# A change to a kernel

A Trainium2 kernel in raw Bass. Each change is traced through the code before it is run; then its result is given, and at the end why.

## The inputs

From the reference program:

~~~python
kernel_name = 'mk_gnn_ffn_d1_gnn_r8_2a9615'
~~~

The reference program's inputs, by name, type and shape:

~~~text
x: float32 [1250, 1024]
src: int32 [20000]
dst: int32 [20000]
edge_type_8: int32 [20000]
L0_gnn_weight: float32 [8, 1024, 1024]
L0_gnn_root: float32 [1024, 1024]
L0_gnn_bias: float32 [1024]
L0_gnn_w_gate: float32 [2048, 1024]
L0_gnn_b_gate: float32 [1024]
L0_ffn_weight: float32 [1024, 1024]
L0_ffn_gamma: float32 [1024]
L0_ffn_beta: float32 [1024]
~~~

## The kernel

This version passes the check below. Parts that the changes do not touch are left out, as marked.

~~~python
import contextlib
from contextlib import ExitStack
import concourse.bass as bass
from concourse import mybir
F32, F32R = mybir.dt.float32, mybir.dt.float32r
F16, BF16, I32 = mybir.dt.float16, mybir.dt.bfloat16, mybir.dt.int32
ALU = mybir.AluOpType
ACT = mybir.ActivationFunctionType
AX = mybir.AxisListType
P = 128
N, D, R, E = 1250, 1024, 8, 20000
TP = 125
NT = N // TP
KT = D // P
H = 512
NH = D // H
EC = E // TP
PAIRS = (E + NT * (2 * P - 1)) // (2 * P)
CH = 2 * PAIRS
AHEAD = 4
GS = 2 * AHEAD
CHX = CH + GS
STG = 4
NB = 5
LN_EPS = 1e-5
MAGIC = 1.5 * 2.0 ** 23
assert PAIRS % AHEAD == 0 and EC % NB == 0
def build(nc, x, src, dst, etype, wall, bias, bgate, wffn, gamma, beta, out):
    ctx = ExitStack()
    with ctx:
        def sb(name, shape, dt):
            return ctx.enter_context(nc.sbuf_tensor(name, shape, dt))
        def sem(name):
            return ctx.enter_context(nc.semaphore(name))
        y_dram = [nc.dram_tensor(f"y_dram{j}", [R * N, H], F32, kind="Internal").ap() for j in range(NH)]
        rz_dram = nc.dram_tensor("rz_dram", [2 * NH * N, H], F32, kind="Internal").ap()
        agg_dram = nc.dram_tensor("agg_dram", [N, H], F32, kind="Internal").ap()
        inv_dram = nc.dram_tensor("inv_dram", [P * NT * R, 1], F32, kind="Internal").ap()
        tern_dram = nc.dram_tensor("tern_dram", [KT * P, D], BF16, kind="Internal").ap()
        y2_dram = nc.dram_tensor("y2_dram", [N, D], F32, kind="Internal").ap()
        xn_dram = nc.dram_tensor("xn_dram", [N, D], F32, kind="Internal").ap()
# ... lines 42 to 47 left out
        gath = sb("gath", [P, 6, H], F32)
# ... lines 49 to 61 left out
        mv = sb("mv", [P, NT, 2], F32)
        stats = sb("stats", [P, 2, 6], F32)
        sm = sb("sm", [P, 64], F32)
        amax = sb("amax", [P, NT], F32)
        def bank(name):
            return ctx.enter_context(nc.psum_tensor(name, [P, H], F32))
# ... lines 68 to 71 left out
        fb = yb + ab
        gb = [yb, ab]
        mb = ab + [perm_b, cnt_b]
        MB = len(mb)
        big = agg[:, :, :].rearrange("p t c -> p (t c)")
        gbig = gath[:, :, :].rearrange("p s c -> p (s c)")
        T = [big[:, i * D:(i + 1) * D] for i in range(5)]
        G = [gbig[:, i * D:(i + 1) * D] for i in range(3)]
        EV = evict[:, :, :].rearrange("p s c -> p (s c)")
# ... lines 81 to 86 left out
        xl_ready = sem("xl_ready")
        tr_ready = sem("tr_ready")
        tr_hi = sem("tr_hi")
        tr_lo = sem("tr_lo")
# ... lines 91 to 105 left out
        w_hi_done = sem("w_hi_done")
        w_lo_done = sem("w_lo_done")
        y_ready = sem("y_ready")
        y_free = sem("y_free")
        y_stored = [sem("y_stored0"), sem("y_stored1")]
        oh_ready = sem("oh_ready")
        oh_used = sem("oh_used")
        eq_ready = sem("eq_ready")
        idx_ready = sem("idx_ready")
        s_inv = sem("s_inv")
        scratch_free = sem("scratch_free")
        agg_set = sem("agg_set")
        agg_out = sem("agg_out")
        icopy = sem("icopy")
        icopy_seen = sem("icopy_seen")
        g_landed = [sem(f"g_landed{i}") for i in range(GS)]
        gw_landed = [sem(f"gw_landed{i}") for i in range(GS)]
        msg_hi_done = sem("msg_hi_done")
        msg_lo_done = sem("msg_lo_done")
        agg_mm = sem("agg_mm")
        agg_added = sem("agg_added")
        root_added = sem("root_added")
        ul_in = sem("ul_in")
        ur_out = sem("ur_out")
        w_kept = sem("w_kept")
        u_summed = sem("u_summed")
        a_in = [sem("a_in0"), sem("a_in1")]
        x_in = [sem("x_in0"), sem("x_in1")]
        z_in = [sem("z_in0"), sem("z_in1")]
        y2_out = [sem("y2_out0"), sem("y2_out1")]
        xn_out = [sem("xn_out0"), sem("xn_out1")]
        s_nm = sem("s_nm")
        th_done = sem("th_done")
        xl2_ready = sem("xl2_ready")
        base_ready = sem("base_ready")
        s_bc = sem("s_bc")
        gate_ready = [sem("gate_ready0"), sem("gate_ready1")]
        gate_taken = sem("gate_taken")
        y2_ready = sem("y2_ready")
        n_ready = sem("n_ready")
        xn_ready = sem("xn_ready")
# ... lines 147 to 170 left out
        OHW = NB * (P + 2 * CH + CH + TP + 3 + NT * R)
        def batch_slot(s):
            at, res = s * OHW, []
            for w in (P, 2 * CH, CH, TP + 3, NT * R):
                res.append(big16[:, at:at + NB * w].rearrange("p (c w) -> p c w", c=NB))
                at += NB * w
            return res
# ... lines 178 to 181 left out
        WS = w_stage[:, :, :].rearrange("p s c -> p (s c)")
        A = [G[0], G[1]]
        Xx = [G[2], T[0]]
        Rr = [T[1], T[2]]
        Zz = [T[3], T[4]]
        Xn = [WS[:, 0:D], WS[:, D:2 * D]]
        Xe = [Xn[0], Xn[1], Xx[0]]
        Ze = [Zz[0], Zz[1], Xx[1]]
        E_ORDER = [NT - 2, NT - 1] + list(range(NT - 2))
        exb, evb = extra[:, :].bitcast(BF16), EV.bitcast(BF16)
        Qb = [exb[:, 0:D], exb[:, D:2 * D], exb[:, 2 * D:3 * D]]
        qT = [q[:, 0:KT * TP].rearrange("p (k n) -> p k n", k=KT) for q in (exb[:, 3 * D:4 * D], evb[:, 0:D])]
        XA = T + G + [X0, X1]
        TR_BEFORE = [(0, 1), (2,), (3, 4), (5, 6, 7), (8, 9)] + [()] * 5
        LN_GROUPS = ((0, 3), (3, NT))
# ... lines 197 to 206 left out
        rows = lambda ap, t: ap[t * TP:(t + 1) * TP, :]
        rz_v = rz_dram.rearrange("(u n) c -> n u c", u=2 * NH)
        f = lambda ap: ap.bitcast(F32)
        pairs_b1 = [0] + [2 if m % 4 == 3 and m < 32 else 1 for m in range(1, 4 * NT - 3)] + [0] * 3
        pairs_c1 = [0] * 2 + [2, 3] * (NT - 1)
        pairs_c2 = [3, 2] * (NT - 2) + [3] + [0] * 3
        assert 2 * sum(pairs_b1) == PAIRS and sum(pairs_c1) + sum(pairs_c2) == PAIRS
        LOOPS = (
# ... lines 215 to 219 left out
        ROOT_R = 17
        def stored(u):
            return (u - 1 if isinstance(u, int) and u > ROOT_R else u) * NT
        def loop(eng, iters):
            return eng.Fori(0, iters) if iters > 1 else contextlib.nullcontext(0)
        def sorts(n, s, m):
            return n == 2 and s * NT + m < EC // NB // 2
        block = ctx.enter_context(nc.Block())
        def with_pairs(n, s, m):
            pairs = LOOPS[n][3]
            if pairs is None:
                return []
            at = sum(pairs[:s * NT + m])
            return range(at, at + pairs[s * NT + m])
        def before(n):
            return sum(lp[1] * sum(lp[3]) for lp in LOOPS[:n] if lp[3] and lp[4] == LOOPS[n][4])
        def lo_half(dve, n0, t):
            for h in range(2):
                dve.wait_ge(tr_hi, n0 + h + 1)
                dst3 = (xt_lo[:, 4 * h:4 * h + 4, t * TP:(t + 1) * TP])
                hi3 = f(xt_hi[:, 4 * h:4 * h + 4, t * TP:(t + 1) * TP])
                dve.tensor_tensor(dst3, tb[h][:, 0:4 * TP].rearrange("p (k n) -> p k n", k=4), hi3,
                                  ALU.subtract).then_inc(tr_lo, 1)
        @block.sync
        def _(sp):
            def load_w(g, k):
                sp.dma_start(w_stage[:, k % STG, :], wall[g * P:(g + 1) * P, :]).then_inc(w_landed[k % STG], 16)
# ... lines 247 to 250 left out
            for t in range(3, NT):
                sp.dma_start(XA[t][0:TP, :], rows(x, t)).then_inc(s_x[t], 16)
                if t < 3 + KT - STG:
                    k = t - 3 + STG
                    sp.wait_ge(w_lo_done, k - STG + 1)
                    load_w(k, k)
            for n, (first, iters, units, _, half) in enumerate(LOOPS):
                table, t0 = ((y_dram[0], 0), (y_dram[1], 8), (rz_dram, 16))[0 if first < 8 else 1 if first < 16 else 2]
                with loop(sp, iters) as i:
                    for s in range(units):
                        u = i * units + (first + s)
                        for m in range(NT):
                            if m < KT:
                                sp.wait_ge(w_lo_done, u * KT + (KT + m - STG + 1))
                                sp.dma_start(w_stage[:, m % STG, :], wall[bass.ds(u * (KT * P) + (KT + m) * P, P), :]
                                             ).then_inc(w_landed[m % STG], 16)
# ... lines 267 to 276 left out
                                for t in range(2):
                                    sp.dma_start(U_left[t][0:TP, :], rz_dram[t * TP:(t + 1) * TP, :]).then_inc(ul_in, 16)
                            if (n, s, m) == (5, 1, 8):
                                sp.wait_ge(agg_added, 2 * PAIRS + MB)
                                sp.dma_start(rz_dram[N:2 * N, :].rearrange("(t p) c -> p t c", p=TP), agg[0:TP, :, :]
                                             ).then_inc(ur_out, 16)
                            if n == 1 and s == 1 and m < KT:
                                sp.wait_ge(tern_c, m + 1)
                                sp.dma_start(tern_dram[m * P:(m + 1) * P, :], tern_out[m % 2]
                                             ).then_inc(tern_st[m % 2], 16)
            for k in range(KT):
                sp.wait_ge(w_lo_done, 21 * KT + k - STG + 1)
                load_w(21 * KT + k, k)
            def load_u(t):
                sp.dma_start(A[t % 2][0:TP, :].rearrange("p (u c) -> p u c", u=2), rz_v[t * TP:(t + 1) * TP, 0:2, :]
                             ).then_inc(a_in[t % 2], 16)
            sp.wait_ge(ur_out, 16)
            for t in range(NT + 2):
                s = t % 2
                if t < NT:
                    if t >= 2:
                        sp.wait_ge(base_ready, t - 1)
                        load_u(t)
                        sp.wait_ge(y2_ready, t - 1)
                    elif t == 1:
                        sp.wait_ge(th_done, 2)
                        sp.wait_ge(tr_ready, 2 * NT + 4)
                    sp.dma_start(Xx[s][0:TP, :], rows(x, t)).then_inc(x_in[s], 16)
                if 2 <= t < NT:
                    sp.wait_ge(y2_ready, t - 1)
                    sp.dma_start(rows(y2_dram, t - 2), Zz[s][0:TP, :]).then_inc(y2_out[s], 16)
                    sp.wait_ge(y2_out[s], 16 * (t // 2))
                    sp.wait_ge(n_ready, t - 1)
                if t < NT:
                    sp.dma_start(Zz[s][0:TP, :].rearrange("p (u c) -> p u c", u=2), rz_v[t * TP:(t + 1) * TP, 2:4, :]
                                 ).then_inc(z_in[s], 16)
                if 2 <= t < NT:
                    sp.wait_ge(xn_ready, t - 1)
                    sp.dma_start(rows(xn_dram, t - 2), Xn[s][0:TP, :]).then_inc(xn_out[s], 16)
            def load_y(v):
                if v >= 3:
                    sp.wait_ge(o_out[v % 3], 16 * (v // 3))
                sp.dma_start(Ze[v % 3][0:TP, :], rows(y2_dram, E_ORDER[v])).then_inc(ze_in[v % 3], 16)
            ternary = tern_dram.rearrange("(o p) c -> p o c", p=P)
            sp.wait_ge(base_ready, NT)
            sp.wait_ge(xl2_ready, NT)
            sp.dma_start(tern_w[1].rearrange("p o k c -> p o (k c)"), ternary[:, 4:8, :]).then_inc(s_tern, 16)
            sp.wait_ge(y2_ready, NT)
            for q in range(2):
                sp.wait_ge(y2_out[q], 16 * (NT // 2 - 1))
                sp.wait_ge(xn_out[q], 16 * (NT // 2 - 1))
            sp.dma_start(Xe[2][0:TP, :], rows(xn_dram, E_ORDER[2])).then_inc(xe_in[2], 16)
            sp.dma_start(tern_w[0].rearrange("p o k c -> p o (k c)"), ternary[:, 0:4, :]).then_inc(s_tern, 16)
            load_y(2)
            for v in range(NT):
                sp.wait_ge(f_done, 2 * (v + 1))
                sp.dma_start(rows(out, E_ORDER[v]), Ze[v % 3][0:TP, :]).then_inc(o_out[v % 3], 16)
                if v + 3 < NT:
                    load_y(v + 3)
            for q in range(3):
                sp.wait_ge(o_out[q], 16 * ((NT + 2 - q) // 3))
        @block.tensor
        def _(pe):
            def transpose_tile(src_tile, n0):
                for h in range(2):
                    if n0 + h >= 2:
                        pe.wait_ge(tr_lo, n0 + h - 1)
                    for q in range(4):
                        ins = pe.transpose(tb[h][:, q * TP:(q + 1) * TP],
                                           src_tile[0:TP, (4 * h + q) * P:(4 * h + q + 1) * P], ident[0:TP, 0:TP])
                    ins.then_inc(tr_ready, 1)
            def transpose_u(t):
                for h, part in enumerate((U_left[t][0:TP, :], agg[0:TP, t, :])):
                    pe.wait_ge(tr_lo, 2 * NT + 2 * t + h - 1)
                    for q in range(4):
                        ins = pe.transpose(tb[h][:, q * TP:(q + 1) * TP], part[:, q * P:(q + 1) * P], ident[0:TP, 0:TP])
                    ins.then_inc(tr_ready, 1)
            def ranks():
                w2 = 2 * EC
                pe.wait_ge(s_const, 7)
                pe.wait_ge(oh_tile, 1)
                for q in range(NT // 2):
                    for n, tri, m in ((2 * q, ones_b, P), (2 * q + 1, low_tri, TP)):
                        if n >= 2:
                            pe.wait_ge(rank_used, n - 1)
                        pe.matmul(ab[n % 2][0:m, 0:w2], tri[:, 0:m], oh_t[:, q * w2:(q + 1) * w2], start=True, stop=True
                                  ).then_inc(rank_ready, 1)
            def chunk(c, e, pair, b):
                pe.wait_ge(msg_lo_done, c + 1)
                if e == 0:
                    pe.wait_ge(agg_added, pair + 1)
                pe.matmul(mb[b][0:TP, :], onehot[:, e, 0:TP], msg_hi[:, e, :], start=e == 0, stop=False)
                pe.matmul(mb[b][0:TP, :], onehot[:, e, 0:TP], msg_lo[:, e, :], start=False, stop=e == 1
                          ).then_inc(agg_mm, 1)
            def sort_batch(b, s):
                ohl, rhs, _, ohlow, oh80 = batches[s]
                pe.wait_ge(oh_ready, b + 1)
                for c in range(NB):
                    end = c == NB - 1
                    pe.matmul(perm_b[:, 0:2 * CH], ohl[:, c, :], rhs[:, c, :], start=False, stop=end, skip_group_check=True)
                    ins = pe.matmul(cnt_b[0:TP, 0:NT * R], ohlow[:, c, 0:TP], oh80[:, c, :], start=False, stop=end,
                                    skip_group_check=True)
                ins.then_inc(oh_used, 1)
            def products(bank_j, s, k, m):
                xh, xl = xt_hi[:, k, m * TP:(m + 1) * TP], xt_lo[:, k, m * TP:(m + 1) * TP]
                o = bank_j[0:TP, :]
                pe.matmul(o, xh, w_hi[:, s, k, :], start=k == 0, stop=False)
                pe.matmul(o, xh, w_lo[:, s, k, :], start=False, stop=False)
                return pe.matmul(o, xl, w_hi[:, s, k, :], start=False, stop=k == KT - 1)
            pe.wait_ge(s_const, 5)
            for n, (first, iters, units, pairs, half) in enumerate(LOOPS):
                with loop(pe, iters) as i:
                    for s in range(units):
                        for m in range(NT):
                            u = i * units + (first + s)
                            if n == 0 and s == 0:
                                for t in TR_BEFORE[m]:
                                    pe.wait_ge(xl_ready, t + 1)
                                    transpose_tile(XA[t], 2 * t)
                                pe.wait_ge(tr_lo, 2 * (m + 1))
                            todo = [(i * (2 * sum(pairs)) + (2 * (before(n) + p) + e + half * CH), e,
                                     i * sum(pairs) + (before(n) + p + half * PAIRS), (before(n) + p) % MB)
                                    for p in with_pairs(n, s, m) for e in range(2)]
                            if (n, s) == (4, 1) and m >= 2:
                                pe.wait_ge(root_added, m - 1)
                            elif (n, s) == (5, 0) and m < 2:
                                pe.wait_ge(root_added, NT - 1 + m)
                            else:
                                pe.wait_ge(y_free, stored(u) + (m + 1))
                            gaps = {}
                            for q in range(len(todo)):
                                gaps.setdefault(KT - 1 - (len(todo) - 1 - q) * 6 // len(todo), []).append(todo[q])
                            for k in range(KT):
                                if m == 0:
                                    pe.wait_ge(w_lo_done, u * KT + (k + 1))
                                ins = products(yb[m % 2], s % 2, k, m)
                                if k == KT - 1:
                                    ins.then_inc(y_ready, 1)
                                for c in gaps.get(k, []):
                                    chunk(*c)
                            if n == 0 and (s, m) == (0, NT - 1):
                                ranks()
                            if n == 1 and s == 1 and m < KT:
                                pe.wait_ge(tern_ready, m + 1)
                                if m >= 2:
                                    pe.wait_ge(tern_c, m - 1)
                                tbb = tb[m % 2][:, :].bitcast(BF16)
                                for k in range(KT):
                                    ins = pe.transpose(tbb[:, k * P:(k + 1) * P], tern_v[m][:, k * P:(k + 1) * P], ident_b[:, :])
# ... lines 426 to 429 left out
                                pe.matmul(cnt_b[0:TP, 0:NT * R], z[:, 0:TP], z[:, 0:NT * R], start=True, stop=True)
                            if sorts(n, s, m):
                                sort_batch(i * (EC // NB // 2) + (s * NT + m), m % 2)
                            if (n, s) == (5, 1) and m in (7, 8):
                                pe.wait_ge(ul_in, 32)
                                pe.wait_ge(agg_added, 2 * PAIRS + MB)
                                transpose_u(m - 7)
            def gate(t, j):
                pe.wait_ge(tr_lo, 2 * NT + 2 * (t + 1))
                if t >= 2:
                    pe.wait_ge(gate_taken, 2 * (t - 2) + j + 1)
                for k in range(KT):
                    if t == 0:
                        pe.wait_ge(w_lo_done, (20 + j) * KT + k + 1)
                    ins = products(gb[t % 2][j], j, k, t)
                ins.then_inc(gate_ready[j], 1)
            def transpose_a(t):
                pe.wait_ge(a_in[t % 2], 16 * (t // 2))
                transpose_tile(A[t % 2], 2 * NT + 2 * t)
            pe.wait_ge(y_free, stored(20) + 2)
            for t, j in ((0, 0), (1, 0), (0, 1), (1, 1)):
                gate(t, j)
            transpose_a(2)
            for t in range(2, NT):
                if t + 1 < NT:
                    transpose_a(t + 1)
                gate(t, 0)
                gate(t, 1)
            def transpose_q(t):
                pe.wait_ge(q_ready, t + 1)
                if t >= 2:
                    pe.wait_ge(qt_done, t - 1)
                else:
                    pe.wait_ge(tr_lo, 4 * NT)
                tbb = tb[t % 2][:, :].bitcast(BF16)
                for k in range(KT):
                    ins = pe.transpose(tbb[:, k * P:k * P + TP], Qb[t % 3][0:TP, k * P:(k + 1) * P], ident_b[0:TP, 0:TP])
                ins.then_inc(qt_ready, 1)
            transpose_q(0)
            transpose_q(1)
            pe.wait_ge(s_tern, 32)
            for t in range(NT):
                pe.wait_ge(qt_done, t + 1)
                for j in range(NH):
# ... lines 474 to 483 left out
        def _(act):
            def tr_half(n, t, h):
                act.wait_ge(tr_ready, n + 1)
                act.activation(xt_hi[:, 4 * h:4 * h + 4, t * TP:(t + 1) * TP],
                               tb[h][:, 0:4 * TP].rearrange("p (k n) -> p k n", k=4), ACT.Copy).then_inc(tr_hi, 1)
            def w_split_hi(landed, s, k):
                act.wait_ge(w_landed[k % STG], landed)
                act.activation(w_hi[:, s, k, :], w_stage[:, k % STG, :], ACT.Copy).then_inc(w_hi_done, 1)
# ... lines 492 to 494 left out
            def sqrt_group(g):
                t0, t1 = LN_GROUPS[g]
                act.wait_ge(sd_ready, g + 1)
                act.activation(mv[0:TP, t0:t1, 1], mv[0:TP, t0:t1, 1], ACT.Sqrt).then_inc(sd_done, 1)
# ... lines 499 to 501 left out
            for n, (first, iters, units, pairs, half) in enumerate(LOOPS):
                with loop(act, iters) as i:
                    for s in range(units):
                        u = i * units + (first + s)
                        for m in range(NT):
                            if n == 0 and s == 0 and m < NT // 2:
                                for t in TR_BEFORE[m]:
                                    for h in range(2):
                                        tr_half(2 * t + h, t, h)
                                if m == 0:
                                    sqrt_group(1)
# ... lines 513 to 517 left out
                            for p in with_pairs(n, s, m):
                                q = before(n) + p
                                for e in range(2):
# ... lines 521 to 523 left out
                                    if half == 0:
                                        act.wait_ge(gw_landed[s6], landed)
                                        scale = w_slot[:, s6, :]
                                    else:
                                        scale = w_all[:, bass.ds(i * (2 * sum(pairs)) + (2 * q + e), 1)]
                                    act.wait_ge(agg_mm, i * (2 * sum(pairs)) + (2 * q + e + half * CH + 1))
# ... lines 530 to 533 left out
                                    act.wait_ge(y_stored[m % 2], stored(u) * 8 + 16 * (m // 2))
                                act.activation(evict[0:TP, m % 2, :], yb[m % 2][0:TP, :], ACT.Copy).then_inc(y_free, 1)
                            if (n, s) == (5, 1) and m in (7, 8):
                                for h in range(2):
                                    tr_half(2 * NT + 2 * (m - 7) + h, m - 7, h)
                            if n == 1 and s == 1 and m < KT:
                                act.wait_ge(tern_t, m + 1)
                                if m >= 2:
                                    act.wait_ge(tern_st[m % 2], 16 * (m // 2))
                                act.activation(tern_out[m % 2], tb[m % 2][:, :].bitcast(BF16), ACT.Copy
                                               ).then_inc(tern_c, 1)
            act.wait_ge(y_ready, 20 * NT)
            for k in range(KT):
                w_split_hi(16 * (21 * 2 + k // STG + 1), 1, k)
            def tanh(t):
                s = t % 2
                if t >= 2:
                    act.wait_ge(y2_ready, t - 1)
                    act.activation(Rr[s][0:TP, :], A[s][0:TP, :], ACT.Tanh).then_inc(th_done, 1)
                else:
                    act.wait_ge(ur_out, 16)
                    for h, part in enumerate((U_left[t][0:TP, :], agg[0:TP, t, :])):
                        ins = act.activation(Rr[s][0:TP, h * H:(h + 1) * H], part, ACT.Tanh)
                    ins.then_inc(th_done, 1)
                act.wait_ge(th_done, t + 1)
                act.wait_ge(x_in[s], 16 * (t // 2 + 1))
                act.wait_ge(s_nm, 1)
                act.activation(A[s][0:TP, :], Xx[s][0:TP, :], ACT.Identity, bias=nmean[0:TP, t:t + 1],
                               scale=mv[0:TP, t, 1:2]).then_inc(xl2_ready, 1)
            for t in range(2):
                tanh(t)
            for t in range(NT):
                if t + 2 < NT:
                    for h in range(2):
                        tr_half(2 * NT + 2 * (t + 2) + h, t + 2, h)
                act.wait_ge(sd_ready, t + 3)
                act.activation(sm[0:TP, 0:1], sm[0:TP, 0:1], ACT.Sqrt).then_inc(sd_done, 1)
                if t + 2 < NT:
                    tanh(t + 2)
            for t in range(NT):
                act.wait_ge(qt_ready, t + 1)
                if t >= 2:
                    act.wait_ge(f_ready, 2 * (t - 1))
                act.activation(qT[t % 2], tb[t % 2][:, :].bitcast(BF16).rearrange("p (k n) -> p k n", k=KT)[:, :, 0:TP],
                               ACT.Copy).then_inc(qt_done, 1)
                if t + 3 < NT:
                    act.wait_ge(q_ready, t + 1)
                    act.dma_start(Xe[t % 3][0:TP, :], rows(xn_dram, E_ORDER[t + 3])).then_inc(xe_in[t % 3], 16)
        @block.vector
        def _(dve):
            steps = [0]
            def done(ins):
                steps[0] += 1
                ins.then_inc(s_dve, 1)
                dve.wait_ge(s_dve, steps[0])
            dve.sem_inc(agg_added, MB)
            def row_stats(tile, mean_var, wait=True):
                for h in range(2):
                    done(dve.bn_stats(stats[0:TP, h, :], tile[:, h * H:(h + 1) * H]))
                done(dve.bn_aggr(mean_var, stats[0:TP, 0:2, :].rearrange("p a b -> p (a b)")))
            def normalise(t):
                dve.tensor_scalar(XA[t][0:TP, :], XA[t][0:TP, :], mv[0:TP, t, 0:1], mv[0:TP, t, 1:2], ALU.subtract, ALU.mult
                                  ).then_inc(xl_ready, 1)
            for g, (t0, t1) in enumerate(LN_GROUPS):
                for t in range(t0, t1):
                    dve.wait_ge(s_x[t], 16)
                    row_stats(XA[t][0:TP, :], mv[0:TP, t, :])
                dve.tensor_scalar(mv[0:TP, t0:t1, 1], mv[0:TP, t0:t1, 1], LN_EPS, None, ALU.add).then_inc(sd_ready, 1)
                dve.wait_ge(sd_done, g + 1)
# ... lines 603 to 605 left out
                if g == 0:
                    for t in range(2):
                        lo_half(dve, 2 * t, t)
            for t in range(2, NT):
                lo_half(dve, 2 * t, t)
            dve.wait_ge(s_edges, 48)
            done(dve.tensor_copy(srcf, ei[0]))
# ... lines 613 to 618 left out
            tl = cur
            done(dve.scalar_tensor_tensor(lowf, tl, -float(TP), dstf, ALU.mult, ALU.add))
            for t in range(NT):
                ins = dve.tensor_scalar(oh_t[:, t * EC:(t + 1) * EC], tl, float(t), None, ALU.is_equal)
            ins.then_inc(oh_tile, 1)
            done(dve.tensor_copy(typf, ex[11].bitcast(I32)))
            done(dve.scalar_tensor_tensor(k80, tl, float(R), typf, ALU.mult, ALU.add))
            done(dve.scalar_tensor_tensor(bfld, typf, float(P), lowf, ALU.mult, ALU.add))
            done(dve.tensor_scalar(bfld, bfld, 1.0, None, ALU.add))
            for o in range(KT):
# ... lines 629 to 656 left out
            o3 = oh_t.rearrange("p (t c) -> p t c", t=NT)
            done(dve.tensor_tensor(v3, v3, delta_t[0:TP, :].unsqueeze(2).to_broadcast([TP, NT, EC]), ALU.add))
            done(dve.tensor_tensor(rankV, rankV, oh_t, ALU.mult))
            done(dve.tensor_reduce(pcf, rankV.rearrange("p (t c) -> p c t", t=NT), AX.X, ALU.add))
            pos_i, lane_i = tile_a.bitcast(I32), tile_b.bitcast(I32)
# ... lines 662 to 667 left out
            i128 = cumT[:, 2 * CHX:2 * CHX + CH]
            done(dve.tensor_scalar(i128, iota[:, :], float(P), None, ALU.mult))
            done(dve.memset(ca, float(NT - 1)))
            done(dve.memset(cb, float(NT - 1)))
# ... lines 672 to 675 left out
            done(dve.tensor_copy(tile_i[0:1, :], ca[0:1, :].rearrange("o (c e) -> o c e", e=2)[:, :, 0]))
            dve.tensor_scalar(low_s[:, :], ca, float(R), None, ALU.mult).then_inc(scratch_free, 1)
            dve.wait_ge(part_out, 1)
            done(dve.tensor_scalar(thr, psums[:, 0:1], 1.0 / (D * D), None, ALU.mult))
            done(dve.tensor_scalar(thr, thr, 0.7, None, ALU.mult))
            done(dve.tensor_scalar(nthr, thr, -1.0, None, ALU.mult))
            for o in range(KT):
                dve.wait_ge(s_wf[o % 2], 16 * (KT // 2 + o // 2 + 1))
# ... lines 684 to 686 left out
                dve.wait_ge(tern_ready, o + 1)
                done(dve.scalar_tensor_tensor(G2b, w, 1.0, tern_v[o], ALU.mult, ALU.mult, accum_out=asum[:, o:o + 1]))
                dve.scalar_tensor_tensor(G2b, tern_v[o], 1.0, tern_v[o], ALU.mult, ALU.mult,
                                         accum_out=asum[:, KT + o:KT + o + 1]).then_inc(wf_used, 1)
                dve.wait_ge(wf_used, KT + o + 1)
# ... lines 692 to 696 left out
            def bc(ap, w):
                return ap.unsqueeze(2).to_broadcast([TP, NB, w])
            def io(w):
                return iota[0:TP, 0:w].unsqueeze(1).to_broadcast([TP, NB, w])
            with dve.Fori(0, 2) as i:
                for b20 in range(EC // NB // 2):
# ... lines 703 to 710 left out
                    dve.wait_ge(eq_ready, b + 1)
                    dve.tensor_tensor(rhs[:, :, 0:CH], eq, bc(cols(srcf), CH), ALU.mult)
                    dve.tensor_tensor(rhs[:, :, CH:2 * CH], eq, bc(cols(bfld), CH), ALU.mult).then_inc(oh_ready, 1)
            dve.wait_ge(oh_used, EC // NB + 2)
            sv = big[:, 0:4 * CH].rearrange("p (a c) -> p a c", a=4)
# ... lines 716 to 728 left out
            done(dve.tensor_scalar(sv[:, 0, :], sv[:, 0, :], 0.0, None, ALU.max))
            done(dve.scalar_tensor_tensor(idx_all[:, 0, 0:CH], sv[:, 0, :], float(N), perm_b[:, 0:CH], ALU.mult, ALU.add))
            done(dve.scalar_tensor_tensor(sv[:, 1, :], low, float(NT * R), sv[:, 0, :], ALU.mult, ALU.add))
            done(dve.tensor_tensor(idx_all[:, 1, 0:CH], sv[:, 1, :], low_s[:, 0:CH], ALU.add))
            dve.tensor_copy(low_s[:, 0:CH], low).then_inc(idx_ready, 1)
            def split(c, at, half):
                e, s6, n = at % 2, at % GS, c + half * CH
                factor = w_slot[:, s6, :] if half == 0 else w_all[:, bass.ds(c, 1)]
                dve.wait_ge(agg_mm, n + 1)
                dve.tensor_scalar(onehot[:, e, 0:TP], iota[:, 0:TP], low_s[:, bass.ds(c, 1)], None, ALU.is_equal)
                dve.wait_ge(msg_hi_done, n + 1)
                dve.scalar_tensor_tensor(msg_lo[:, e, :], gslot[s6], factor, f(msg_hi[:, e, :]),
                                         ALU.mult, ALU.subtract).then_inc(msg_lo_done, 1)
                if half == 0:
                    dve.tensor_copy(w_all[:, bass.ds(c, 1)], w_slot[:, s6, :]).then_inc(w_kept, 1)
            def add(p, at, half):
                v = dve.value_load(tile_i[0:1, bass.ds(p, 1)], min_val=0, max_val=NT - 1)
                dve.wait_ge(agg_mm, 2 * p + (2 * half * PAIRS + 4))
                dve.wait_ge(agg_added, p + (half * PAIRS + MB))
                acc = agg[0:TP, bass.ds(v, 1), :]
                dve.tensor_tensor(acc, acc, mb[at % MB][0:TP, :].unsqueeze(1), ALU.add).then_inc(agg_added, 1)
            def edges(first, last, half):
                def step(p, at):
                    for e in range(2):
                        split(2 * p + (2 + e), 2 * at + 2 + e, half)
                    add(p, at, half)
                n = (last - first - (last == PAIRS)) // AHEAD
                if n > 1:
                    with dve.Fori(0, n) as i:
                        for j in range(AHEAD):
                            step(i * AHEAD + (first + j), first + j)
                    first += n * AHEAD
                for p in range(first, last):
                    if p + 1 < PAIRS:
                        step(p, p)
                    else:
                        add(p, p, half)
            dve.wait_ge(idx_ready, 2)
            for half in range(NH):
                split(0, 0, half)
                split(1, 1, half)
                dve.wait_ge(agg_set, 16 * (half + 1))
                if half == 0:
                    edges(0, PAIRS, 0)
                    continue
                at = sum(pairs_c1[:NT])
                edges(0, at, 1)
                for m in range(NT):
                    edges(at, at + pairs_c1[NT + m], 1)
                    at += pairs_c1[NT + m]
                    dve.wait_ge(y_ready, ROOT_R * NT + m + 1)
                    dve.wait_ge(agg_added, PAIRS + at + MB)
                    dve.tensor_tensor(agg[0:TP, m, :], yb[m % 2][0:TP, :], agg[0:TP, m, :], ALU.add).then_inc(root_added, 1)
                    dve.wait_ge(root_added, m + 1)
                edges(at, PAIRS, 1)
            done(dve.tensor_tensor(nmean[0:TP, :], mv[0:TP, :, 0], mv[0:TP, :, 1], ALU.mult))
            dve.tensor_scalar(nmean[0:TP, :], nmean[0:TP, :], -1.0, None, ALU.mult).then_inc(s_nm, 1)
            for t in range(2):
                lo_half(dve, 2 * NT + 2 * t, t)
            mvt = sm[0:TP, 2:4]
            for t in range(NT):
                s = t % 2
                r, xx, z, xn = (b[s][0:TP, :] for b in (Rr, Xx, Zz, Xn))
                dve.wait_ge(base_ready, t + 1)
                for j in range(NH):
                    dve.wait_ge(gate_ready[j], t + 1)
                    dve.tensor_tensor(z[:, j * H:(j + 1) * H], gb[t % 2][j][0:TP, :], z[:, j * H:(j + 1) * H], ALU.add
                                      ).then_inc(gate_taken, 1)
                dve.wait_ge(gate_taken, 2 * t + 2)
                done(dve.tensor_tensor(z, z, r, ALU.mult))
                dve.tensor_tensor(z, z, xx, ALU.add).then_inc(y2_ready, 1)
                dve.wait_ge(y2_ready, t + 1)
                row_stats(z, mvt)
                done(dve.tensor_scalar(sm[0:TP, 1:2], mvt[:, 1:2], LN_EPS, LN_EPS, ALU.add, ALU.mult))
                dve.tensor_tensor(sm[0:TP, 0:1], sm[0:TP, 1:2], mvt[:, 1:2], ALU.add).then_inc(sd_ready, 1)
                if t >= 2:
                    dve.wait_ge(xn_out[s], 16 * (t // 2))
                else:
                    dve.wait_ge(s_bc, 48)
                dve.scalar_tensor_tensor(xn, z, mvt[:, 0:1], X0[0:TP, :], ALU.subtract, ALU.mult).then_inc(n_ready, 1)
                if t + 2 < NT:
                    lo_half(dve, 2 * NT + 2 * (t + 2), t + 2)
                dve.wait_ge(sd_done, t + 3)
                done(dve.reciprocal(sm[0:TP, 0:1], sm[0:TP, 0:1]))
                dve.wait_ge(n_ready, t + 1)
                dve.scalar_tensor_tensor(xn, xn, sm[0:TP, 0:1], X1[0:TP, :], ALU.mult, ALU.add).then_inc(xn_ready, 1)
                dve.wait_ge(xn_ready, t + 1)
                dve.tensor_reduce(amax[0:TP, t:t + 1], xn, AX.X, ALU.max, apply_absolute_value=True).then_inc(xn_maxed, 1)
            dve.wait_ge(xn_maxed, NT)
            dve.tensor_reduce(gmx[0:TP, :], amax[0:TP, :], AX.X, ALU.max).then_inc(gm_in, 1)
            dve.wait_ge(part_out, 2)
            done(dve.tensor_scalar(tot_n, psums[:, 1:2], 1.0, None, ALU.max))
            done(dve.reciprocal(tot_n, tot_n))
            done(dve.tensor_tensor(alpha, psums[:, 0:1], tot_n, ALU.mult))
            dve.wait_ge(gm_out, 1)
            done(dve.tensor_scalar(gms[0:TP, :], gms[0:TP, :], 1e-8, 1.0 / 127.0, ALU.max, ALU.mult))
            done(dve.reciprocal(qinv[0:TP, :], gms[0:TP, :]))
            done(dve.tensor_tensor(outscale[0:TP, :], gms[0:TP, :], alpha[0:TP, :], ALU.mult))
            for t in range(NT + 2):
                if t < NT:
                    a = Xe[t % 3][0:TP, :]
                    if t >= 2:
                        dve.wait_ge(xe_in[t % 3], 16 * (t // 3 + (t % 3 == 2)))
                    done(dve.tensor_scalar(a, a, qinv[0:TP, :], 127.0, ALU.mult, ALU.min))
                    done(dve.tensor_scalar(a, a, -127.0, MAGIC, ALU.max, ALU.add))
                    if t >= 3:
                        dve.wait_ge(qt_ready, t - 2)
                    dve.tensor_scalar(Qb[t % 3][0:TP, :], a, -MAGIC, None, ALU.add).then_inc(q_ready, 1)
                if t >= 2:
# ... lines 838 to 841 left out
                    for j in range(NH):
                        dve.wait_ge(f_ready, 2 * m + j + 1)
                        zj = z[:, j * H:(j + 1) * H]
                        dve.scalar_tensor_tensor(zj, fb[2 * (m % 2) + j][0:TP, :], outscale[0:TP, :], zj, ALU.mult, ALU.add
                                                 ).then_inc(f_done, 1)
        @block.gpsimd
        def _(pool):
# ... lines 849 to 859 left out
            def w_split_lo(done_hi, s, k):
                pool.wait_ge(w_hi_done, done_hi)
                pool.tensor_tensor(w_lo[:, s, k, :], w_stage[:, k % STG, :], f(w_hi[:, s, k, :]), ALU.subtract
                                   ).then_inc(w_lo_done, 1)
            for k in range(KT):
                w_split_lo(k + 1, 0, k)
            def triangles():
                pool.wait_ge(tr_lo, 2 * NT)
                pool.memset(ones_b, 1.0)
                pool.memset(low_tri, 1.0).then_inc(s_const, 1)
                pool.wait_ge(s_const, 6)
                pool.affine_select(out=low_tri, in_=low_tri, compare_op=ALU.is_gt, fill=0.0, base=0,
                                   pattern=[[1, 128]], channel_multiplier=-1).then_inc(s_const, 1)
            def load_ffn(o):
                if o >= 2:
                    pool.wait_ge(wf_used, o - 1)
                if o >= KT:
                    pool.wait_ge(scratch_free, 1)
                pool.dma_start(T[o % 2], wffn[(o % KT) * P:(o % KT + 1) * P, :]).then_inc(s_wf[o % 2], 16)
            def part_sum(n):
                pool.wait_ge(part_in, n + 1)
                pool.partition_all_reduce(psums[:, 0:2], both, P, bass.bass_isa.ReduceOp.add).then_inc(part_out, 1)
# ... lines 882 to 894 left out
            def set_agg(half):
                pool.dma_start(agg[0:TP, :, :], bias[half * H:(half + 1) * H].unsqueeze(0).unsqueeze(0).to_broadcast([TP, NT, H])
                               ).then_inc(agg_set, 16)
            for n, (first, iters, units, pairs, half) in enumerate(LOOPS):
# ... lines 899 to 935 left out
                                pool.dma_start(rz_dram[0:N, :], agg_dram, accum_op=ALU.add, max_dma_last_dim=4 * H
                                               ).then_inc(u_summed, 16)
                            if n == 0 and s == 0 and m == 5:
                                triangles()
                            if n == 0 and s == 0 and 6 <= m:
                                load_ffn(2 * m - 12)
                                load_ffn(2 * m - 11)
                            if n == 0 and (s, m) == (1, 2):
                                part_sum(0)
                            if n == 1 and s == 0 and m < KT:
                                load_ffn(KT + m)
                            if n == 1 and (s, m) == (1, NT - 1):
                                part_sum(1)
            for k in range(KT):
                w_split_lo(21 * KT + k + 1, 1, k)
            for q in range(2):
                pool.wait_ge(y_stored[q], 8 * stored(20))
            pool.dma_start(EV[0:TP, :], bgate.unsqueeze(0).to_broadcast([TP, D])).then_inc(s_bc, 16)
            pool.wait_ge(agg_added, 2 * PAIRS + MB)
            pool.wait_ge(th_done, 2)
            pool.wait_ge(tr_ready, 2 * NT + 4)
            for ap, dest in ((gamma, X0), (beta, X1)):
                pool.dma_start(dest[0:TP, :], ap.unsqueeze(0).to_broadcast([TP, D])).then_inc(s_bc, 16)
            pool.wait_ge(s_bc, 48)
            for t in range(NT):
                s = t % 2
                a, xx, r, z = (b[s][0:TP, :] for b in (A, Xx, Rr, Zz))
                pool.wait_ge(xl2_ready, t + 1)
                pool.tensor_tensor(r, r, a, ALU.subtract)
                pool.tensor_tensor(xx, xx, a, ALU.add)
                pool.wait_ge(z_in[s], 16 * (t // 2 + 1))
                pool.tensor_tensor(z, z, EV[0:TP, :], ALU.add).then_inc(base_ready, 1)
            pool.wait_ge(gm_in, 1)
            pool.partition_all_reduce(gms[0:TP, :], gmx[0:TP, :], TP, bass.bass_isa.ReduceOp.max).then_inc(gm_out, 1)
def kernel(**inputs):
    import numpy as np
    from concourse import bacc
    from concourse.bass_utils import run_bass_kernel_spmd
    a = {k: np.asarray(v) for k, v in inputs.items()}
    rel, root, wg = a["L0_gnn_weight"], a["L0_gnn_root"], a["L0_gnn_w_gate"]
    mats = [(rel[r], j) for j in range(NH) for r in range(R)]
# ... lines 977 to 985 left out
    args = [nc.dram_tensor(f"in_{k}", v.shape, mybir.dt.from_np(v.dtype), kind="ExternalInput").ap()
            for k, v in arrays.items()]
    args.append(nc.dram_tensor("out_y", (N, D), F32, kind="ExternalOutput").ap())
# ... lines 989 to 992 left out
~~~

## The check

Each version is built for the chip and then run in the instruction-level simulator with its race detector on. The run must end, and the outputs must be finite and agree with the reference within bounds. A version can fail by a data race, a semaphore race, a deadlock, NaN or inf, wrong values, a read of memory that it has not written, or a refusal by the build. The simulator fills memory that was never written with NaN and refuses most reads of bytes that still belong to an earlier tile.

## Change 1, to the kernel above

~~~diff
--- before.py
+++ after.py
@@ -126,6 +126,8 @@
         agg_added = sem("agg_added")
         root_added = sem("root_added")
         ul_in = sem("ul_in")
+        s_bg = sem("s_bg")
+        up_in = sem("up_in")
         ur_out = sem("ur_out")
         w_kept = sem("w_kept")
         u_summed = sem("u_summed")
@@ -291,19 +293,23 @@
                 sp.dma_start(A[t % 2][0:TP, :].rearrange("p (u c) -> p u c", u=2), rz_v[t * TP:(t + 1) * TP, 0:2, :]
                              ).then_inc(a_in[t % 2], 16)
             sp.wait_ge(ur_out, 16)
+            sp.wait_ge(w_lo_done, 22 * KT)
+            for t in (2, 3):
+                sp.dma_start(Xn[t % 2][0:TP, :].rearrange("p (u c) -> p u c", u=2), rz_v[t * TP:(t + 1) * TP, 0:2, :]
+                             ).then_inc(up_in, 16)
             for t in range(NT + 2):
                 s = t % 2
                 if t < NT:
                     if t >= 2:
                         sp.wait_ge(base_ready, t - 1)
                         load_u(t)
-                        sp.wait_ge(y2_ready, t - 1)
+                        sp.wait_ge(y2_ready, 2 * (t - 1))
                     elif t == 1:
                         sp.wait_ge(th_done, 2)
                         sp.wait_ge(tr_ready, 2 * NT + 4)
                     sp.dma_start(Xx[s][0:TP, :], rows(x, t)).then_inc(x_in[s], 16)
                 if 2 <= t < NT:
-                    sp.wait_ge(y2_ready, t - 1)
+                    sp.wait_ge(y2_ready, 2 * (t - 1))
                     sp.dma_start(rows(y2_dram, t - 2), Zz[s][0:TP, :]).then_inc(y2_out[s], 16)
                     sp.wait_ge(y2_out[s], 16 * (t // 2))
                     sp.wait_ge(n_ready, t - 1)
@@ -321,7 +327,7 @@
             sp.wait_ge(base_ready, NT)
             sp.wait_ge(xl2_ready, NT)
             sp.dma_start(tern_w[1].rearrange("p o k c -> p o (k c)"), ternary[:, 4:8, :]).then_inc(s_tern, 16)
-            sp.wait_ge(y2_ready, NT)
+            sp.wait_ge(y2_ready, 2 * NT)
             for q in range(2):
                 sp.wait_ge(y2_out[q], 16 * (NT // 2 - 1))
                 sp.wait_ge(xn_out[q], 16 * (NT // 2 - 1))
@@ -405,7 +411,7 @@
                                 pe.wait_ge(y_free, stored(u) + (m + 1))
                             gaps = {}
                             for q in range(len(todo)):
-                                gaps.setdefault(KT - 1 - (len(todo) - 1 - q) * 6 // len(todo), []).append(todo[q])
+                                gaps.setdefault(KT - 1 - (len(todo) - 1 - q) * 8 // len(todo), []).append(todo[q])
                             for k in range(KT):
                                 if m == 0:
                                     pe.wait_ge(w_lo_done, u * KT + (k + 1))
@@ -444,16 +450,20 @@
                     ins = products(gb[t % 2][j], j, k, t)
                 ins.then_inc(gate_ready[j], 1)
             def transpose_a(t):
-                pe.wait_ge(a_in[t % 2], 16 * (t // 2))
-                transpose_tile(A[t % 2], 2 * NT + 2 * t)
+                if t < 4:
+                    pe.wait_ge(up_in, 32)
+                else:
+                    pe.wait_ge(a_in[t % 2], 16 * (t // 2))
+                transpose_tile((Xn if t < 4 else A)[t % 2], 2 * NT + 2 * t)
             pe.wait_ge(y_free, stored(20) + 2)
             for t, j in ((0, 0), (1, 0), (0, 1), (1, 1)):
                 gate(t, j)
             transpose_a(2)
+            transpose_a(3)
             for t in range(2, NT):
-                if t + 1 < NT:
+                gate(t, 0)
+                if 2 < t < NT - 1:
                     transpose_a(t + 1)
-                gate(t, 0)
                 gate(t, 1)
             def transpose_q(t):
                 pe.wait_ge(q_ready, t + 1)
@@ -548,7 +558,8 @@
             def tanh(t):
                 s = t % 2
                 if t >= 2:
-                    act.wait_ge(y2_ready, t - 1)
+                    act.wait_ge(y2_ready, 2 * (t - 1))
+                    act.wait_ge(a_in[s], 16 * (t // 2))
                     act.activation(Rr[s][0:TP, :], A[s][0:TP, :], ACT.Tanh).then_inc(th_done, 1)
                 else:
                     act.wait_ge(ur_out, 16)
@@ -562,13 +573,16 @@
                                scale=mv[0:TP, t, 1:2]).then_inc(xl2_ready, 1)
             for t in range(2):
                 tanh(t)
+            for t in (2, 3):
+                for h in range(2):
+                    tr_half(2 * NT + 2 * t + h, t, h)
             for t in range(NT):
-                if t + 2 < NT:
-                    for h in range(2):
-                        tr_half(2 * NT + 2 * (t + 2) + h, t + 2, h)
                 act.wait_ge(sd_ready, t + 3)
                 act.activation(sm[0:TP, 0:1], sm[0:TP, 0:1], ACT.Sqrt).then_inc(sd_done, 1)
                 if t + 2 < NT:
+                    if t >= 2:
+                        for h in range(2):
+                            tr_half(2 * NT + 2 * (t + 2) + h, t + 2, h)
                     tanh(t + 2)
             for t in range(NT):
                 act.wait_ge(qt_ready, t + 1)
@@ -783,7 +797,7 @@
                 edges(at, PAIRS, 1)
             done(dve.tensor_tensor(nmean[0:TP, :], mv[0:TP, :, 0], mv[0:TP, :, 1], ALU.mult))
             dve.tensor_scalar(nmean[0:TP, :], nmean[0:TP, :], -1.0, None, ALU.mult).then_inc(s_nm, 1)
-            for t in range(2):
+            for t in range(4):
                 lo_half(dve, 2 * NT + 2 * t, t)
             mvt = sm[0:TP, 2:4]
             for t in range(NT):
@@ -791,29 +805,31 @@
                 r, xx, z, xn = (b[s][0:TP, :] for b in (Rr, Xx, Zz, Xn))
                 dve.wait_ge(base_ready, t + 1)
                 for j in range(NH):
+                    zj, rj, xj = (b[:, j * H:(j + 1) * H] for b in (z, r, xx))
                     dve.wait_ge(gate_ready[j], t + 1)
-                    dve.tensor_tensor(z[:, j * H:(j + 1) * H], gb[t % 2][j][0:TP, :], z[:, j * H:(j + 1) * H], ALU.add
-                                      ).then_inc(gate_taken, 1)
-                dve.wait_ge(gate_taken, 2 * t + 2)
-                done(dve.tensor_tensor(z, z, r, ALU.mult))
-                dve.tensor_tensor(z, z, xx, ALU.add).then_inc(y2_ready, 1)
-                dve.wait_ge(y2_ready, t + 1)
-                row_stats(z, mvt)
+                    dve.tensor_tensor(zj, gb[t % 2][j][0:TP, :], zj, ALU.add).then_inc(gate_taken, 1)
+                    dve.wait_ge(gate_taken, 2 * t + j + 1)
+                    done(dve.tensor_tensor(zj, zj, rj, ALU.mult))
+                    dve.tensor_tensor(zj, zj, xj, ALU.add).then_inc(y2_ready, 1)
+                    dve.wait_ge(y2_ready, 2 * t + j + 1)
+                    done(dve.bn_stats(stats[0:TP, j, :], zj))
+                done(dve.bn_aggr(mvt, stats[0:TP, 0:2, :].rearrange("p a b -> p (a b)")))
                 done(dve.tensor_scalar(sm[0:TP, 1:2], mvt[:, 1:2], LN_EPS, LN_EPS, ALU.add, ALU.mult))
                 dve.tensor_tensor(sm[0:TP, 0:1], sm[0:TP, 1:2], mvt[:, 1:2], ALU.add).then_inc(sd_ready, 1)
                 if t >= 2:
                     dve.wait_ge(xn_out[s], 16 * (t // 2))
                 else:
-                    dve.wait_ge(s_bc, 48)
+                    dve.wait_ge(s_bc, 32)
+                    dve.wait_ge(tr_ready, 2 * NT + 8)
                 dve.scalar_tensor_tensor(xn, z, mvt[:, 0:1], X0[0:TP, :], ALU.subtract, ALU.mult).then_inc(n_ready, 1)
-                if t + 2 < NT:
-                    lo_half(dve, 2 * NT + 2 * (t + 2), t + 2)
                 dve.wait_ge(sd_done, t + 3)
                 done(dve.reciprocal(sm[0:TP, 0:1], sm[0:TP, 0:1]))
                 dve.wait_ge(n_ready, t + 1)
                 dve.scalar_tensor_tensor(xn, xn, sm[0:TP, 0:1], X1[0:TP, :], ALU.mult, ALU.add).then_inc(xn_ready, 1)
                 dve.wait_ge(xn_ready, t + 1)
                 dve.tensor_reduce(amax[0:TP, t:t + 1], xn, AX.X, ALU.max, apply_absolute_value=True).then_inc(xn_maxed, 1)
+                if 2 <= t < NT - 2:
+                    lo_half(dve, 2 * NT + 2 * (t + 2), t + 2)
             dve.wait_ge(xn_maxed, NT)
             dve.tensor_reduce(gmx[0:TP, :], amax[0:TP, :], AX.X, ALU.max).then_inc(gm_in, 1)
             dve.wait_ge(part_out, 2)
@@ -950,13 +966,13 @@
                 w_split_lo(21 * KT + k + 1, 1, k)
             for q in range(2):
                 pool.wait_ge(y_stored[q], 8 * stored(20))
-            pool.dma_start(EV[0:TP, :], bgate.unsqueeze(0).to_broadcast([TP, D])).then_inc(s_bc, 16)
+            pool.dma_start(EV[0:TP, :], bgate.unsqueeze(0).to_broadcast([TP, D])).then_inc(s_bg, 16)
             pool.wait_ge(agg_added, 2 * PAIRS + MB)
             pool.wait_ge(th_done, 2)
             pool.wait_ge(tr_ready, 2 * NT + 4)
             for ap, dest in ((gamma, X0), (beta, X1)):
                 pool.dma_start(dest[0:TP, :], ap.unsqueeze(0).to_broadcast([TP, D])).then_inc(s_bc, 16)
-            pool.wait_ge(s_bc, 48)
+            pool.wait_ge(s_bg, 16)
             for t in range(NT):
                 s = t % 2
                 a, xx, r, z = (b[s][0:TP, :] for b in (A, Xx, Rr, Zz))
~~~

### Trace

1. Hunks in order.
- Semaphores `s_bg` and `up_in` are added.
- SP: waits `w_lo_done` 22*KT, loads U tiles 2 and 3 into `Xn[0]`, `Xn[1]`, and its `y2_ready` thresholds double.
- PE: the `gaps` factor goes from 6 to 8. `transpose_a(2)` and `(3)` read `Xn`. Later transposes sit between gate(t,0) and gate(t,1).
- ACT: `tanh` adds an `a_in` wait. `tr_half` for tiles 2 and 3 is hoisted, the rest move after the Sqrt.
- DVE: four `lo_half` before the loop. Gate, multiply, add and bn_stats run per half. `s_bc` falls to 32, a `tr_ready` 2*NT+8 wait is added, and `lo_half` goes to the end of the trip.
- Pool: the bgate load moves to `s_bg`, and the wait becomes `s_bg` 16.

2. Are the `Xn` bytes free for the early load? `WS` flattens `w_stage`, so `Xn[0]` is slots 0,1 and `Xn[1]` slots 2,3. The last users are `w_split_hi` and `w_split_lo(21 * KT + k + 1, 1, k)`. Each Pool split waits `w_hi_done`, so it follows the ACT read. The count is 8 per unit for 22 units, 176 = 22*KT, and SP waits for exactly that. The bytes are free. `Xn` is already stored by SP to the F32 `xn_dram`, so its dtype suits both the load and the transpose.

3. Is the source ready? `rz_v[..., 0:2]` covers rows 0..N-1 and N..2N-1. The second part is covered by `ur_out` 16. The first is the accumulate target; its printed reader `U_left` is loaded by SP earlier in the program, and the lines before that load are left out. PE waits `up_in` 32, the total of the two DMAs, so sharing one semaphore does not let a partial count pass.

4. DVE overwrites `Xn[0]` at t=0 and `Xn[1]` at t=1. PE's `tr_ready` totals are 2*NT=20 after x, 24 after `transpose_u`, 28 after tiles 2 and 3. The new wait is 2*NT+8 = 28. This closes the write-after-read.

5. Can that wait hang? PE runs gates (0,0),(1,0),(0,1),(1,1), needing `tr_lo` up to 24, then transposes 2 and 3. Transpose 3 needs `tr_lo` 25 and 26. DVE makes these in the pre-loop `lo_half` of tile 2, fed by ACT's hoisted `tr_half`. ACT first finishes tanh(0) and tanh(1), which need `s_nm` (issued by DVE before `lo_half`) and `x_in`. SP loads x tile 1 after `th_done` 2, which tanh(1) raises before its `x_in` wait. No cycle appears.

6. xt tile columns 2 and 3 are overwritten earlier. The `tr_half` writes wait for `tr_ready` 25 and more, from PE instructions after every x product of unit 19. The Trainium skill's TensorE page says matmuls complete in program order, so those reads are over.

7. First trip. DVE t=0: `gate_taken` 1, `y2_ready` 1, stats[0]; then 2, 2, stats[1]; then bn_aggr. Each wait, 2*t+j+1, matches its count, and `done` closes the multiply and statistics. SP at t=2 needs `y2_ready` 2, both halves of tile 0. ACT tanh(2) needs the same before overwriting `Rr[0]`, and now `a_in[0]` 16. `load_u(2)` follows `base_ready` 1, raised after Pool used `A[0]`.

8. `A` reuse after the hoist. Tile 4 goes to `A[0]` after `base_ready` 3, hence after tanh(2)'s Identity write and Pool's read; no PE read of tile 2 in `A` remains. Before tanh(4) overwrites `A[0]`, ACT at t=2 runs `tr_half` for tile 4, which waits `tr_ready` 29 and 30. The PE read is therefore closed. Tile 9 at t=7 has the same order, ahead of `xl2_ready` NT and the `tern_w[1]` load.

9. Middle trip for deadlock, t=2. DVE's tail `lo_half(…, 4)` needs `tr_hi` from ACT after transpose_a(4). PE reaches it after gate(3,0), needing `tr_lo` 28 (pre-loop) and `gate_taken` 3 (DVE t=1). It also needs `a_in[0]` 32: SP iteration 4 needs `base_ready` 3, already seen by DVE t=2, and iteration 3 needs `y2_ready` 4, `n_ready` 2, `xn_ready` 2, all earlier. ACT needs `sd_ready` 5, issued earlier in the trip. In general transpose t+2 needs only `lo_half` of t+1, made at the end of trip t-1. The chain advances.

10. Last trips. PE transposes 4..9 for t=3..8. ACT converts 4..9 for t=2..7, DVE likewise. With tiles 0..3, `tr_lo` ends at 20+8+12=40=4*NT, the count `transpose_q` wants. gate(9,*) needs 40, raised at DVE t=7. For `tb` reuse, index n waits `tr_lo` n-1, covering the previous same-parity index.

11. `gaps`: with 6 chunks the slots are 1,2,3,5,6,7; with 4, 1,3,5,7; with 2, 3,7. All lie in 0..7 and the last stays after `y_ready`. Does an earlier chunk wait on this tile's product? In unit 17 DVE completes the tile's `edges` before waiting `y_ready`, so the splits do not depend on it. ACT's printed message work for m precedes its evict for m. Earlier chunks already preceded `y_ready` under factor 6, and that order of dependencies is unchanged. Banks in `mb` are separate from `yb`.

12. Broadcast loads. Pool reads `EV` after `s_bg` 16. Gamma and beta are the printed increments of `s_bc`, so DVE's 32 means both have landed before `X0` or `X1` is read. Does Pool proceeding early expose `X0`? The printed tail has no other reader before DVE, and the loads keep their `th_done` and `tr_ready` waits.

13. `Zz` and `Xx` reuse: the store and reload wait for both halves by 2*(t-1), and the reload of `Zz` also waits `n_ready`. The final SP wait 2*NT = 20 equals the total. Bodies left out could hold another use of `y2_ready` or `s_bc`; the verdict rests on the printed ones.

14. The riskiest new access is DVE's write of `Xn` over the U tiles PE transposes, closed by `dve.wait_ge(tr_ready, 2 * NT + 8)`. The closest liveness risk, the tail `lo_half`, also resolves. No fault was found, so the forecast is a pass.

Verdict before the run: it passes the check (chance of passing: 88 in 100).

### Result

The version passed the check.

## Why change 1 passed

A near version failed with a data race:

~~~text
RaceCondition: Single-core race (core 0)
READ(gath) without proper synchronization with prior op WRITE(gath) that updates a_in0 to 16, but this READ only waited on a_in0 >= 0. The prior op is SDMA packets on HWDGE queue of SP (qSPDynamicHW) engines 0,1,2,3,4 (#396 on engine 0).
Prior Instruction I-1542 :  SP DMACopy wait:S[base_ready]>=1 out=[dt.float32@gath_set:[[3072, 125], [512, 2], [1, 512]]] in=[dt.float32@rz_dram_set+128000:[[512, 125], [640000, 2], [1, 512]]] queue=qSPDynamicHW mode=Copy oob_is_err=True cce_op=AluOpType.bypass single_packet=False ant_dge_precooked=True  update:S[a_in0]+=16
[cut]
~~~

From that version to this one (the hunks that bear on the fault; 5 others are left out):

~~~diff
--- before.py
+++ after.py
@@ -560,4 +560,5 @@
                 if t >= 2:
                     act.wait_ge(y2_ready, 2 * (t - 1))
+                    act.wait_ge(a_in[s], 16 * (t // 2))
                     act.activation(Rr[s][0:TP, :], A[s][0:TP, :], ACT.Tanh).then_inc(th_done, 1)
                 else:
~~~

The rule from the code is that each reader of `A[s]` needs a path from the DMA that `load_u` starts. In the kernel before the change ACT had one indirectly. `transpose_a` waited on `a_in` and read `A`, and ACT's `tr_half` waited on the resulting `tr_ready` before `tanh(t + 2)`.

This change makes tiles 2 and 3 transpose from `Xn` under `up_in`, so their `tr_ready` no longer says anything about `A`. `y2_ready` does not cover the load either: DVE raises it without waiting for `a_in`. The line that closes the gap is `act.wait_ge(a_in[s], 16 * (t // 2))`, which asks for 16 at tiles 2 and 3.

The near version lacked that line. Its message names an SP DMACopy into `gath` from offset 128000 = 2 * 125 * 512, the tile 2 load into `A[0]`, and a read that waited only for `a_in0 >= 0`. The reader is cut off; it is likely ACT's Tanh of tile 2. From tile 4 on the `tr_half` before `tanh` would still have carried the wait.

The early `Xn` loads are held by `up_in` 32 for PE, and DVE's first writes there by `tr_ready` 28.

On a chip. No chip run of this version is shown, and a pass in the simulator leaves that open.

The trace in hindsight. The forecast was right. Step 7 holds the deciding fact, "and now `a_in[0]` 16", but passes over it without saying that the old cover through PE's `transpose_a` was gone for tiles 2 and 3. Step 14 ranked DVE's `Xn` write as riskiest instead; that is a real hazard and is closed, but it is not the one the near run reported. Step 3 leaned on left-out lines for rows 0..N-1 of `rz_dram`, step 11 on partly printed ACT message work, and step 13 on unseen bodies. The pass settles those doubts for the simulator only.

To carry over. When a transpose or other consumer is moved to a second copy of the data, list every engine that reached the first copy through that consumer's semaphore, and check that each now waits on the load of the buffer it still reads.
